# Convolution block, self-attention and top-one expert routing with capacity

A Trainium2 kernel in raw Bass, and a series of changes to it. Each change is traced through the code, then its result is given.

For each of four images the kernel runs a convolution block, attention over 4096 tokens in eight query groups of 512, and a layer norm whose logits choose one of eight experts per token; a final loop runs the experts. `stream` gives the tensor, vector, scalar and GPSIMD engines the same list of groups, so work for a neighbouring image is interleaved with the 16 attention steps of a group. Small products pass through a ring of two halves of `ps_a`: the tensor engine raises `a_full` per entry and the vector engine raises `a_used` when it has read one, both counted from a running `base`. `BANK` lists the uses of the single buffer `ps_m`, among them the transposes T0 to T7, which the scalar engine copies into `xT` in the "keys" group and elsewhere into two halves of `y` under `x2_full` and `x2_ready`. `finish` completes the last image after its "last" group.

## The inputs

The reference program's inputs, by name, type and shape:

~~~text
x: float32 [4, 64, 64, 64]
L0_tok_conv1_w: float32 [16, 64]
L0_tok_conv1_b: float32 [16]
L0_tok_bn_gamma: float32 [16]
L0_tok_bn_beta: float32 [16]
L0_tok_bn_mean: float32 [16]
L0_tok_bn_var: float32 [16]
L0_tok_conv2_w: float32 [9, 16]
L0_tok_conv2_b: float32 [9]
L0_attn_Wq: float32 [64, 64]
L0_attn_bq: float32 [64]
L0_attn_Wk: float32 [64, 64]
L0_attn_bk: float32 [64]
L0_attn_Wv: float32 [64, 64]
L0_attn_bv: float32 [64]
L0_attn_Wo: float32 [64, 64]
L0_attn_bo: float32 [64]
L0_ffn_gate_w: float32 [64, 8]
L0_ffn_gate_b: float32 [8]
L0_ffn_w1: float32 [8, 64, 256]
L0_ffn_b1: float32 [8, 256]
L0_ffn_w2: float32 [8, 256, 64]
L0_ffn_b2: float32 [8, 64]
~~~

## The kernel

This version passes the check below. Parts that the changes do not touch are left out, as marked.

~~~python
from contextlib import ExitStack
import numpy as np
import concourse.bass as bass
from concourse import mybir
F32 = mybir.dt.float32
F32R = mybir.dt.float32r
F16 = mybir.dt.float16
I32 = mybir.dt.int32
ALU = mybir.AluOpType
ACT = mybir.ActivationFunctionType
AX = mybir.AxisListType
P = 128
LN_EPS = 1e-5
BN_EPS = 1e-5
class Order:
    def __init__(self, eng, sem, base):
        self.eng, self.sem, self.base, self.n = eng, sem, base, 0
    def did(self, ins):
        ins.then_inc(self.sem, 1)
        self.n += 1
        return self.n
    def need(self, n):
        self.eng.wait_ge(self.sem, self.base + n)
    def then(self, ins):
        self.need(self.did(ins))
def tower(nc, x, conv1_w, conv1_b, bn_gamma, bn_beta, bn_mean, bn_var, conv2_w, conv2_b,
          Wq, bq, Wk, bk, Wv, bv, Wo, bo, gate_w, gate_b, w1, b1, w2, b2, out, slots_x):
    B, C, HH, WW = x.shape
    CR = conv1_w.shape[0]
    TAPS = conv2_w.shape[0]
    D = WW
    S = C * HH
    N = S // P
    RH = HH // 2
    E = gate_w.shape[1]
    F = w1.shape[2]
    CAP = -(-5 * B * S // (4 * E))
    GQ = 512
    G = S // GQ
    QT = GQ // P
    KC = S // 512
    STEPS = N // 2
    SCALE = float(D) ** -0.5
    LIFT = 8.0 * float(np.log(2.0)) / SCALE
    assert (B, C, HH, WW, CR, TAPS, E, F) == (4, 64, 64, 64, 16, 9, 8, 256)
    HALF = RH * WW
    PCH = HALF // 512
    FC = F // P
    CH = CAP // 512
    assert CH * 512 == CAP
    CENTER_FIRST = [4, 0, 1, 2, 3, 5, 6, 7, 8]
    FR = 20
    NOBODY = float(2 ** 20)
    LAG = 3
    PLAIN = ["", "", "", "aaa", "aaa", "aa", "a", "aaa", "aaa", "aaa", "aaa", "aaa", "aaa", "aaa", "aa", "", ""]
    RING = {
        "plain": PLAIN, "last": [""] * 17,
        "norm": ["", "", "", "", "aaa", "aa", "aaa", "aaaa", "aaaa", "aaaa", "", "aaaa", "aaaa", "", "aaaa", "", ""],
        "root": ["", "", "", "aaaa", "aaaa", "a", "a", "aaaa", "aaaa", "", "aa", "", "aaaa", "aaaa", "aaaa", "", ""],
        "taps": ["", "", "tt", "tt", "ttaa", "aaaa", "", "taa", "aaaa", "taa", "aaaa", "taaa", "aaaa", "aaa", "aaaa", "", ""],
        "keys": ["", "", "k", "a", "aak", "a", "a", "aaa", "k", "aaak", "aaak", "aaaa", "aak", "aaa", "ka", "aaak", "aaaaa"],
        "logits": ["", "", "", "", "aaal", "aaal", "aaal", "aaal", "aaaal", "aaaal", "aaaal", "aaaal", "aaaa", "", "", "", "c"],
    }
    BANK = {
        "plain": {0: "q", 5: "post"},
        "last": {5: "post"},
        "taps": {-1: "conv", 1: "q", 6: "post"},
        "keys": {-1: "T0", 1: "q", 3: "T1", 5: "post", 7: "T2", 8: "T3", 9: "T4", 10: "T5", 11: "T6", 12: "T7"},
        "logits": {0: "post", 1: "q", 3: "T0", 4: "T1", 5: "T2", 6: "T3", 7: "T4", 8: "T5", 9: "T6", 10: "T7"},
    }
    RP = 4
    R32 = 4
    XR = CH
    EARLY = 24
    CHOOSE = 13
    BANK["norm"] = BANK["root"] = BANK["plain"]
    with ExitStack() as ctx:
        ctx.enter_context(nc.allow_non_contiguous_dma(reason="small weights, loaded once"))
        def sb(name, shape, dt=F32):
            return ctx.enter_context(nc.sbuf_tensor(name, shape, dt))
        def psum(name, shape):
            return ctx.enter_context(nc.psum_tensor(name, shape, F32))
        def sem(name):
            return ctx.enter_context(nc.semaphore(name))
# ... lines 85 to 143 left out
        oT = sb("oT", [P, GQ])
        post = sb("post", [P, 2, QT])
        att = sb("att", [P, QT, D])
        lg = sb("lg", [P, N, E])
# ... lines 148 to 183 left out
        y_high = sem("y_high")
        y_ready = sem("y_ready")
        s_tap = sem("s_tap")
        s_ln1 = sem("s_ln1")
        s_ln2 = sem("s_ln2")
        s_cast = sem("s_cast")
        var_ready = sem("var_ready")
        sd_ready = sem("sd_ready")
        xn_ready = sem("xn_ready")
        xt_full = sem("xt_full")
        xt_ready = sem("xt_ready")
        kh_ready = sem("kh_ready")
        kl_ready = sem("kl_ready")
        xs_ready = sem("xs_ready")
        x2_split = sem("x2_split")
        x2_full = sem("x2_full")
        x2_ready = sem("x2_ready")
        h_free = sem("h_free")
        q_full = sem("q_full")
        qh_ready = sem("qh_ready")
        q_ready = sem("q_ready")
        a_full = sem("a_full")
        a_used = sem("a_used")
        max_ready = sem("max_ready")
        mrow_full = sem("mrow_full")
# ... lines 209 to 217 left out
        s_dve2 = sem("s_dve2")
        h_ready = sem("h_ready")
        lg_centred = sem("lg_centred")
        lg_exp = sem("lg_exp")
# ... lines 222 to 249 left out
        def wait_apart(eng, semaphore, value):
            eng.wait_ge(semaphore, value)
            eng.sem_inc(waits[eng.engine], 1)
        TAP_ENTRIES = PCH * TAPS
        KEY_ENTRIES = KC + QT * KC
        START = TAP_ENTRIES + KEY_ENTRIES
        START_K = [TAP_ENTRIES + (0 if c == 0 else 1 + (c - 1) * (QT + 1)) for c in range(KC)]
        START_A = [TAP_ENTRIES + min(2 + c * (QT + 1), KEY_ENTRIES - QT) for c in range(KC)]
        count = {kind: len("".join(RING[kind])) for kind in RING}
        ROUND = 4 * count["taps"] + count["norm"] + count["root"] + count["keys"] + count["logits"]
        assert count["plain"] == KC * QT and count["taps"] == KC * QT + TAPS
        assert count["keys"] == KEY_ENTRIES and count["logits"] == KC * QT + KC + 1
        def stream(eng, start, group, finish):
            start()
            group(0, 0, 0, "plain", START, True)
            with eng.Fori(0, B - 1) as b:
                base = START + count["plain"] + b * ROUND
                with eng.Fori(0, 2) as pair:
                    for i in range(2):
                        group(b, pair * 2 + i + 1, 1 - i, "taps",
                              base + pair * (2 * count["taps"]) + i * count["taps"], True)
                base = base + 4 * count["taps"]
                group(b, 5, 1, "norm", base, True)
                base = base + count["norm"]
                group(b, 6, 0, "root", base, True)
                base = base + count["root"]
                group(b, 7, 1, "keys", base, True)
                base = base + count["keys"]
                group(b + 1, 0, 0, "logits", base, True)
            base = START + count["plain"] + (B - 1) * ROUND
            with eng.Fori(0, 2) as pair:
                for i in range(2):
                    group(B - 1, pair * 2 + i + 1, 1 - i, "plain",
                          pair * (2 * count["plain"]) + (base + i * count["plain"]), False)
            group(B - 1, 5, 1, "norm", base + 4 * count["plain"], False)
            group(B - 1, 6, 0, "root", base + 5 * count["plain"], False)
            group(B - 1, 7, 1, "last", base + 6 * count["plain"], False)
            finish(base + 6 * count["plain"])
        def entries(kind, j):
            before_j = "".join(RING[kind][:j])
            for i, what in enumerate(RING[kind][j]):
                seen = before_j + RING[kind][j][:i]
                yield len(seen), what, seen.count(what)
        FILLS = E * CAP // (FR * P)
        N_CONST = 10 + 4 * 8 + 2 + 5
        ND1 = TAPS
        ND2 = 4
        ND3 = 31
        ND4 = 2 * 2 + 2 * CH * 5
        ROUNDS = B + 1
        block = ctx.enter_context(nc.Block())
        @block.sync
        def _(sp):
            for i, w in enumerate((Wq, Wk, Wv, Wo)):
                for t in range(2 if i < 2 else 1):
                    sp.dma_start(w_nat[:, i, t, :], w).then_inc(consts_in, 16)
            for dst, v in ((bq2, bq), (bk2, bk)):
# ... lines 307 to 327 left out
            def load_x(b):
                for half in range(2):
                    lo = 0 if half == 0 else RH - 1
                    sp.dma_start(
                        xh[half:P:2, 1 - half:RH + 2 - half, :],
# ... lines 333 to 337 left out
            def store_h(b):
                wait_apart(sp, h_ready, G * (b + 1))
                sp.dma_start(out[bass.ds(b, 1)].rearrange("a (p n) d -> p (a n) d", p=P),
                             h[:, bass.ds(b % 2 * N, N), :]).then_inc(stored, 16)
# ... lines 342 to 374 left out
        def _(pool):
# ... lines 376 to 402 left out
            PUT_AT = (2, 4, 6, 8, 10, 12)
            LATE_AT = (1, 2, 4, 6, 8, 10, 12, 14)
            def group(im, g, par, kind, base, more):
                t0 = (im * G + g) * STEPS
                for j in range(STEPS):
                    pool.wait_ge(ph_ready, t0 + j + 1)
                    pool.tensor_tensor(out=pl[:, j % RP, :], in0=p32[:, j % R32, :], in1=ph[:, j % RP, :],
                                       op=ALU.subtract).then_inc(pl_ready, 1)
                    if kind == "taps" or (kind == "plain" and not more):
                        if j == 0:
                            wait_apart(pool, put_ready, im + 1)
                            pool.tensor_copy(xw_now[:], xw[:, bass.ds((g - 1) * (EARLY // 4), EARLY // 4), :])
                            pool.tensor_copy(put_now[:], put_at[:, bass.ds((g - 1) * (EARLY // 4), EARLY // 4)]).then_inc(now_ready, 1)
                            wait_apart(pool, now_ready, im * 4 + g)
                        if j in PUT_AT:
                            n = PUT_AT.index(j)
                            put(put_now[:, n:n + 1], xw_now[:, n, :], put_done)
                        if j == STEPS - 1:
                            pool.wait_ge(put_done, (im * 4 + g) * (4 * EARLY))
                    if kind == "norm" and j in LATE_AT:
                        n = EARLY + LATE_AT.index(j)
                        put(put_at[:, n:n + 1], xw[:, n, :], put_late)
            def finish(base):
                wait_apart(pool, put_ready, B + 1)
                for n in range(N):
                    put(put_at[:, n:n + 1], xw[:, n, :], put_done if n < EARLY else put_late)
            stream(pool, lambda: None, group, finish)
            pool.wait_ge(stored, 16 * B)
            with pool.Fori(0, E // 2) as pair:
                for c in range(2 * CH):
                    k = pair * (2 * CH) + c
                    wait_apart(pool, ym_ready, k + 1)
                    for a in range(4):
                        pool.indirect_dma_start(out_rows, bass.IndirectOffsetOnAxis(ap=add_at[:, c % XR, a:a + 1], axis=0),
                                                ym[:, c % XR, a, :], None, bounds_check=B * S - 1, oob_is_err=False,
                                                compute_op=ALU.add).then_inc(y_out[c % XR], 16)
                    for done in ([c - 1] if c >= 1 else []) + ([c] if c == 2 * CH - 1 else []):
                        pool.wait_ge(y_out[done % XR], (pair * 2 + done // XR + 1) * 64)
                        pool.sem_inc(ym_free, 1)
# ... lines 442 to 444 left out
        def _(pe):
# ... lines 446 to 457 left out
            def ring_free(base, p):
                if p >= 2:
                    pe.wait_ge(a_used, base + p - 1)
            def a_product(base, p, par, a):
                ring_free(base, p)
# ... lines 463 to 471 left out
            def k_product(base, p, im, c):
                ring_free(base, p)
                pe.wait_ge(xt_ready, KC * im + c + 1)
                for part in range(2):
                    mm = pe.matmul(ps_a[:, p % 2, :], wk_p[:, part, :], xT[:, c * 512:(c + 1) * 512],
                                   start=(part == 0), stop=(part == 1))
                mm.then_inc(a_full, 1)
            def logits_product(base, p, im, c):
                ring_free(base, p)
                pe.wait_ge(x2_ready, KC * im + c + 1)
                for n in range(4):
                    mm = pe.matmul(ps_a[:, p % 2, n * 2 * E:(n + 1) * 2 * E], y[:, c % 2, n * P:(n + 1) * P], gw_p[:],
                                   start=True, stop=True)
                mm.then_inc(a_full, 1)
            def count_product(base, p, im):
                ring_free(base, p)
                pe.wait_ge(cp_ready, im + 1)
                pe.matmul(ps_a[:, p % 2, 0:E], before[:], cum[:, 1, N - 1, :], start=True, stop=False)
                pe.matmul(ps_a[:, p % 2, 0:E], ones[:], carry[:], start=False, stop=True).then_inc(a_full, 1)
            def conv_product(im, i):
                pe.wait_ge(x_in, 64 * (im + 1))
                pe.matmul(ps_m[:], w1bd[:], xc[:, bass.ds(i * 512, 512)], start=True, stop=True).then_inc(conv1, 1)
            def transposed(c, full):
                for n in range(4):
                    mm = pe.transpose(ps_m[:, n * P:(n + 1) * P],
                                      xhl[:, 4 * c + n, :, :].rearrange("p t d -> p (t d)"), ident[:])
                mm.then_inc(full, 1)
# ... lines 499 to 534 left out
                                   start=(j == 0 and i == 0 and part == 0), stop=(j == STEPS - 1 and i == 1 and part == 1))
                if part:
                    mm.then_inc(av_done, 1)
            def project(t):
                pe.wait_ge(live_in, t + 1)
                for qt in range(QT):
                    mm = pe.matmul(ps_m[:, qt * (D + 2):(qt + 1) * (D + 2)], oT[:, qt * P:(qt + 1) * P], wg[:],
                                   start=True, stop=True)
                mm.then_inc(post_full, 1)
            def bank(im, g, par, kind, j, before_it):
                what = BANK[kind][j]
                t = im * G + g
                if what == "conv":
                    pe.wait_ge(mrow_ready, t + 1)
                    conv_product(im + 1, g - 1)
                    return
                if before_it is None:
                    wait_apart(pe, mrow_ready, t + 1)
                elif before_it == "conv":
                    pe.wait_ge(y_ready, PCH * (im + 1) + g)
                elif before_it == "q":
                    wait_apart(pe, q_ready, t + 2)
                elif before_it == "post":
                    wait_apart(pe, h_ready, t)
                elif kind == "keys":
                    wait_apart(pe, xt_ready, KC * (im + 1) + int(before_it[1]) + 1)
                else:
                    wait_apart(pe, x2_ready, KC * (im - 1) + int(before_it[1]) + 1)
                if what == "q":
                    if kind == "keys":
                        pe.wait_ge(xt_ready, KC * (im + 1) + 1)
                    q_product(t + 1, 0 if kind == "keys" else g + 1)
                elif what == "post":
                    project(t - 1)
                elif kind == "keys":
                    if what == "T0":
                        wait_apart(pe, xn_ready, im + 2)
                    transposed(int(what[1]), xt_full)
                else:
                    if what in ("T0", "T6"):
                        wait_apart(pe, x2_split, 2 * (im - 1) + 1 + (what == "T6"))
                    transposed(int(what[1]), x2_full)
            def ring(im, g, par, kind, base, p, what, n):
                nxt = im + 1 if kind == "keys" else im
                if what == "a":
                    if n == 0:
                        pe.wait_ge(q_ready, im * G + g + 2)
                    if kind == "keys" and n % QT == 0:
                        pe.wait_ge(kh_ready, KC * nxt + n // QT + 1)
                    a_product(base, p, 1 - par, n)
                elif what == "t":
                    if n == 0:
                        pe.wait_ge(y_ready, PCH * (im + 1) + g)
                    tap_product(base, p, 1 - par, n)
                elif what == "k":
                    k_product(base, p, nxt, n)
                elif what == "l":
                    logits_product(base, p, im - 1, n)
                else:
                    count_product(base, p, im - 1)
            def group(im, g, par, kind, base, more):
                t0 = (im * G + g) * STEPS
                first = isinstance(g, int) and g == 0
                last_bank = None
                for j in range(STEPS):
                    if j >= LAG:
                        lagged = (t0, j - LAG)
                    else:
                        lagged = None if first else (t0 - STEPS, STEPS - LAG + j)
                    pe.wait_ge(ph_ready, t0 + j - 1) if j >= 2 or not (first and kind == "plain") else None
                    here = list(entries(kind, j))
                    if j == 0:
                        for n in range(2):
                            pe.matmul(ps_s[:, n, :], kh[:, n * P:(n + 1) * P], q1[:, par, :], start=True, stop=False)
                        pe.wait_ge(mrow_ready, im * G + g + 1)
                    for i in range(4):
                        if i < 2:
                            n = 2 * j + i
                            dst = ps_s[:, 2 * (j % 2) + i, :]
                            if j > 0:
                                pe.matmul(dst, kh[:, n * P:(n + 1) * P], q1[:, par, :], start=True, stop=False)
                            mm = pe.matmul(dst, kl[:, n * P:(n + 1) * P], q2[:, par, :], start=False, stop=True)
                            if i == 1:
                                mm.then_inc(s_full, 1)
                            if i == 1 and j == 0 and -1 in BANK[kind]:
                                bank(im, g, par, kind, -1, None)
                                last_bank = BANK[kind][-1]
                        elif lagged is not None:
                            if j == LAG and i == 2 and not first:
                                pe.wait_ge(oT_ready, im * G + g)
                            weigh(*lagged, i - 2, im if first else None)
                        if i == 1 and j in BANK[kind] and not (BANK[kind][j] == "post" and kind == "plain" and first):
                            bank(im, g, par, kind, j, last_bank)
                            last_bank = BANK[kind][j]
                        if i < len(here):
                            p, what, n = here[i]
                            ring(im, g, par, kind, base, p, what, n)
                    for p, what, n in here[4:]:
                        ring(im, g, par, kind, base, p, what, n)
                    if kind == "logits" and j == CHOOSE:
                        max_rows(im * G + g + 1)
                if kind == "keys":
                    here = list(entries(kind, STEPS))
                    for i in range(2 * LAG):
                        weigh(t0, STEPS - LAG + i // 2, i % 2)
                        if i < len(here):
                            p, what, n = here[i]
                            ring(im, g, par, kind, base, p, what, n)
                if kind not in ("last", "logits"):
                    max_rows(im * G + g + 1)
                if kind == "logits":
                    for p, what, n in entries(kind, STEPS):
                        ring(im, g, par, kind, base, p, what, n)
            def finish(base):
                t0 = (B * G - 1) * STEPS
                for i in range(2 * LAG):
                    weigh(t0, STEPS - LAG + i // 2, i % 2)
                pe.wait_ge(h_ready, B * G - 1)
                project(B * G - 1)
                for c in range(KC):
                    if c == 0:
                        pe.wait_ge(h_ready, B * G)
                        pe.wait_ge(x2_split, 2 * B - 1)
                    else:
                        pe.wait_ge(x2_ready, KC * (B - 1) + c)
                    if c == 6:
                        pe.wait_ge(x2_split, 2 * B)
                    transposed(c, x2_full)
                    if c >= 1:
                        logits_product(base, c - 1, B - 1, c - 1)
                logits_product(base, KC - 1, B - 1, KC - 1)
                count_product(base, KC, B - 1)
            stream(pe, start, group, finish)
            with pe.Fori(0, E // 2) as pair:
                def turn_in(c):
                    k = pair * (2 * CH) + c
                    wait_apart(pe, xmhl_ready, k + 1)
                    for i in range(4):
                        mm = pe.transpose(ps_a[:, c % 2, i * P:(i + 1) * P],
                                          xmhl[:, i, :, :].rearrange("p t d -> p (t d)"), ident[:])
                    mm.then_inc(xmT_full, 1)
                def hidden(c):
                    k = pair * (2 * CH) + c
                    if c % CH == 0:
# ... lines 679 to 710 left out
        def _(act):
# ... lines 712 to 721 left out
            def root(nth, a, b):
                act.wait_ge(var_ready, nth + 1)
                act.activation(sd[:, a:b], var[:, a:b], ACT.Sqrt).then_inc(sd_ready, 1)
            def take_xT(im, c):
                act.wait_ge(xt_full, im * KC + c + 1)
                act.activation(xT[:, c * 512:(c + 1) * 512], ps_m[:], ACT.Copy).then_inc(xt_ready, 1)
            def take_x2(im, c, base, places):
                if c >= 2:
                    wait_apart(act, a_full, base + places[c - 2] + 1)
                act.wait_ge(x2_full, im * KC + c + 1)
                act.activation(y[:, c % 2, :], ps_m[:], ACT.Copy).then_inc(x2_ready, 1)
            def take_k(im, base, p, c):
                act.wait_ge(a_full, base + p + 1)
# ... lines 735 to 740 left out
            def take_o(t):
                act.wait_ge(av_done, (t + 1) * STEPS)
                act.activation(oT[:], ps_o[:], ACT.Copy).then_inc(oT_ready, 1)
            def exp_logits(im):
                act.wait_ge(lg_centred, im + 1)
                act.activation(lg_e, lg[:], ACT.Exp).then_inc(lg_exp, 1)
# ... lines 747 to 754 left out
                    if c + 1 < KC:
                        take_xT(0, c + 1)
                    take_k(0, 0, START_K[c], c)
            def bank(im, g, par, kind, j, base):
                what = BANK[kind][j]
                if what == "conv":
                    relu(im + 1, g - 1, 1 - par)
                elif what == "q":
                    take_q(im * G + g + 1, 1 - par)
                elif what != "post" and kind == "keys":
                    take_xT(im + 1, int(what[1]))
                elif what != "post":
                    take_x2(im - 1, int(what[1]), base,
                            [p for jj in range(STEPS) for p, w, _ in entries(kind, jj) if w == "l"])
            def group(im, g, par, kind, base, more):
                t0 = (im * G + g) * STEPS
                first = isinstance(g, int) and g == 0
                for j in range(STEPS):
                    act.wait_ge(s_full, t0 + j + 1)
                    if j >= R32 or not (first and kind == "plain"):
                        act.wait_ge(pl_ready, t0 + j - R32 + 1)
                    act.activation(p32[:, j % R32, :], ps_s[:, 2 * (j % 2):2 * (j % 2) + 2, :], ACT.Exp, scale=SCALE)
                    if j == 0 and -1 in BANK[kind]:
                        bank(im, g, par, kind, -1, base)
                    if j >= RP or not (first and kind == "plain"):
                        act.wait_ge(av_done, t0 + j - RP + 1)
                    act.activation(ph[:, j % RP, :], ps_s[:, 2 * (j % 2):2 * (j % 2) + 2, :], ACT.Exp,
                                   scale=SCALE).then_inc(ph_ready, 1)
                    if j in BANK[kind]:
                        bank(im, g, par, kind, j, base)
                    for p, what, n in entries(kind, j):
                        if what == "k":
                            take_k(im + 1, base, p, n)
                    if j == LAG - 1 and not first:
                        take_o(im * G + g - 1)
                    if kind == "root" and j == 8:
                        root(2 * im + 1, 0 if more else N, N + 24)
                    if kind == "logits" and j == 4:
                        root(2 * im, N + 24, 2 * N)
                if kind == "keys":
                    for p, what, n in entries(kind, STEPS):
                        if what == "k":
                            take_k(im + 1, base, p, n)
                    take_o(im * G + g)
                if kind == "logits":
                    exp_logits(im - 1)
            def finish(base):
                take_o(B * G - 1)
                root(2 * B, N + 24, 2 * N)
                for c in range(KC):
                    take_x2(B - 1, c, base, list(range(KC)))
                exp_logits(B - 1)
            stream(act, start, group, finish)
            with act.Fori(0, E // 2) as pair:
                def take_xm(c):
                    act.wait_ge(xmT_full, pair * (2 * CH) + c + 1)
                    act.activation(xmT[:, c % 2, :], ps_a[:, c % 2, :], ACT.Copy).then_inc(xmT_ready, 1)
                take_xm(0)
                for c in range(2 * CH):
                    k = pair * (2 * CH) + c
                    e = pair * 2 + c // CH
                    if c + 1 < 2 * CH:
                        take_xm(c + 1)
# ... lines 818 to 825 left out
        def _(dve):
# ... lines 827 to 889 left out
            def ln_squares(order, which, n0, n1):
                v = ln_place(which, n0, n1)
                if which == 0:
                    scratch = xhl[:, n0:n1, 0, :]
                else:
                    scratch = tmp[:].rearrange("p a r w -> p (a r) w")[:, 0:n1 - n0, :]
                order.then(dve.tensor_tensor(scratch, v, v, ALU.mult))
# ... lines 897 to 909 left out
            def ln1(im, at):
                return Order(dve, s_ln1, im * ND_LN1 + at)
# ... lines 912 to 931 left out
            def tap(im, i, base, p, kk, entry_before=None):
# ... lines 933 to 941 left out
                if kk == 0:
                    dve.tensor_tensor(mine, wd, src, ALU.mult).then_inc(a_used, 1)
                else:
                    if kk == 2:
                        dve.wait_ge(y_ready, PCH * im + i + 1)
                    if kk >= 4:
                        Order(dve, s_tap, (im * PCH + i) * ND1 + 1).need(kk - 3)
                    dve.tensor_tensor(products[kk % 3][:, :, w0:w1_], wd, src, ALU.mult).then_inc(a_used, 1)
                if kk >= 2:
                    add_tap(im, i, kk - 1, entry_before)
# ... lines 952 to 957 left out
            def add_tap(im, i, kk, used):
                w0, w1_ = tap_columns(kk)
                mine = h[:, bass.ds(im % 2 * N + i * 8, 8), w0:w1_]
                order = Order(dve, s_tap, (im * PCH + i) * ND1 + 1 + kk - 1)
                dve.wait_ge(a_used, used)
                if kk >= 2:
                    order.need(0)
                order.did(dve.tensor_tensor(mine, mine, products[kk % 3][:, :, w0:w1_], ALU.add))
            def low_k(im, base, p, c):
                dve.wait_ge(kh_ready, KC * im + c + 1)
                dve.scalar_tensor_tensor(out=kl[0:D, c * 512:(c + 1) * 512], in0=ps_a[0:D, p % 2, :],
                                         scalar=bk2[0:D, :], in1=kh[0:D, c * 512:(c + 1) * 512].bitcast(F32),
                                         op0=ALU.add, op1=ALU.subtract).then_inc(a_used, 1)
            def reduce_a(base, p, a):
                dve.wait_ge(a_full, base + p + 1)
                dve.tensor_reduce(mx[:, a % QT, a // QT:a // QT + 1], ps_a[:, p % 2, :], AX.X, ALU.max).then_inc(a_used, 1)
            def whole_max(t, used):
                dve.wait_ge(a_used, used)
                dve.tensor_reduce(rowmax[:], mx[:], AX.X, ALU.max).then_inc(max_ready, 1)
            def take_max(t, par):
# ... lines 978 to 996 left out
            def residual(im, g):
                order = Order(dve, s_dve2, (im * G + g) * ND2)
                mine = h[:, bass.ds(im % 2 * N + g * QT, QT), :]
                dve.wait_ge(post_full, im * G + g + 1)
                got_o = ps_m[:, 0:QT * (D + 2)].rearrange("p (q d) -> p q d", d=D + 2)
                order.then(dve.reciprocal(post[:, 0, :], got_o[:, :, D:D + 1].rearrange("p q a -> p (q a)")))
                order.then(dve.tensor_tensor(post[:, 1, :], post[:, 0, :],
                                             got_o[:, :, D + 1:D + 2].rearrange("p q a -> p (q a)"), ALU.mult))
                order.then(dve.tensor_tensor(att[:], got_o[:, :, 0:D],
                                             post[:, 1, :].unsqueeze(2).to_broadcast([P, QT, D]), ALU.mult))
                order.then(dve.tensor_tensor(att[:], att[:], bo_all[:].unsqueeze(1).to_broadcast([P, QT, D]), ALU.add))
                dve.tensor_tensor(mine, mine, att[:], ALU.add).then_inc(h_ready, 1)
                assert order.n == ND2
                wait_apart(dve, h_ready, im * G + g + 1)
            def over_e(v):
                return v.unsqueeze(2).to_broadcast([P, N, E])
            def over_n(v):
                return v.unsqueeze(1).to_broadcast([P, N, E])
            def take_logits(base, p, c):
                wait_apart(dve, a_full, base + p + 1)
                dve.tensor_reduce(lg[:, 4 * c:4 * c + 4, :], ps_a[:, p % 2, 0:8 * E].rearrange("p (n t e) -> p n e t", e=E, t=2),
                                  AX.X, ALU.add).then_inc(a_used, 1)
            def choose(im):
                order = Order(dve, s_dve3, im * ND3)
                order.then(dve.tensor_tensor(lg[:], lg[:], over_n(gb_all[:]), ALU.add))
                order.then(dve.tensor_reduce(rt[:, 0, :], lg[:], AX.X, ALU.max))
                order.then(dve.tensor_tensor(oneh[:], lg[:], over_e(rt[:, 0, :]), ALU.is_equal))
                order.then(dve.tensor_tensor(oneh[:], oneh[:], over_n(e_down[:]), ALU.mult))
                order.then(dve.tensor_reduce(rt[:, 1, :], oneh[:], AX.X, ALU.max))
                dve.tensor_tensor(lg[:], lg[:], over_e(rt[:, 0, :]), ALU.subtract).then_inc(lg_centred, 1)
                order.then(dve.tensor_tensor(oneh[:], oneh[:], over_e(rt[:, 1, :]), ALU.is_equal))
                order.then(dve.tensor_copy(cum[:, 0, :, :], oneh[:]))
                src = 0
                for s in (1, 2, 4, 8, 16):
                    order.did(dve.tensor_copy(cum[:, 1 - src, 0:s, :], cum[:, src, 0:s, :]))
                    ins = dve.tensor_tensor(cum[:, 1 - src, s:N, :], cum[:, src, s:N, :], cum[:, src, 0:N - s, :], ALU.add)
                    src = 1 - src
                    if s < 16:
                        order.then(ins)
                    else:
                        ins.then_inc(cp_ready, 1)
                assert order.n == 16, order.n
            def places(im, base, p):
                order = Order(dve, s_dve3, im * ND3 + 16)
                wts = xw[:, :, D:D + 1].rearrange("p n a -> p (n a)")
                numbers = xw[:, :, D + 1:D + 2].rearrange("p n a -> p (n a)")
                wait_apart(dve, lg_exp, im + 1)
                order.then(dve.tensor_reduce(rt[:, 2, :], lg_e, AX.X, ALU.add))
                order.did(dve.reciprocal(rt[:, 3, :], rt[:, 2, :]))
                dve.wait_ge(a_full, base + p + 1)
                order.did(dve.tensor_tensor(carry[:], carry[:], cum[:, 1, N - 1, :], ALU.add))
                dve.tensor_copy(cbase[:], ps_a[:, p % 2, 0:E]).then_inc(a_used, 1)
                dve.wait_ge(a_used, base + p + 1)
                order.then(dve.tensor_tensor(cum[:, 0, :, :], cum[:, 1, :, :], over_n(cbase[:]), ALU.add))
                order.then(dve.tensor_tensor(cum[:, 0, :, :], cum[:, 0, :, :], oneh[:], ALU.mult))
                order.did(dve.tensor_reduce(rt[:, 4, :], cum[:, 0, :, :], AX.X, ALU.add))
                order.then(dve.tensor_tensor(oneh[:], oneh[:], over_n(e_base[:]), ALU.mult))
                order.then(dve.tensor_reduce(rt[:, 5, :], oneh[:], AX.X, ALU.add))
                order.then(dve.tensor_scalar(rt[:, 0, :], rt[:, 4, :], float(CAP), None, ALU.is_le))
                order.did(dve.tensor_tensor(wts, rt[:, 3, :], rt[:, 0, :], ALU.mult))
                order.did(dve.tensor_scalar(rt[:, 1, :], rt[:, 0, :], -4.0 * E * CAP, 4.0 * E * CAP, ALU.mult, ALU.add))
                order.did(dve.tensor_copy(numbers, token[:]))
                order.then(dve.tensor_scalar(rt[:, 2, :], rt[:, 4, :], -1.0, None, ALU.add))
                order.then(dve.tensor_tensor(rt[:, 2, :], rt[:, 2, :], rt[:, 5, :], ALU.add))
                order.did(dve.tensor_scalar(token[:], token[:], float(S), None, ALU.add))
                dve.tensor_tensor(put_at[:], rt[:, 2, :], rt[:, 1, :], ALU.add).then_inc(put_ready, 1)
                assert order.n == ND3 - 16, order.n
# ... lines 1064 to 1093 left out
            def between(im, g, par, kind, more, j):
# ... lines 1095 to 1124 left out
                elif kind == "keys":
# ... lines 1126 to 1134 left out
                    if j == 14:
                        ln_low(1, 0, 24, x2_split)
                elif kind == "last":
                    if j == 8:
                        ln_high(ln2(im, 14), 1, 0, 24)
                        ln_low(1, 0, 24, x2_split)
                elif kind == "logits":
                    if j == 2:
                        rest_var(im - 1)
                    if j == 6:
                        rest_scale(im - 1)
            def rest_var(im):
                wait_apart(dve, put_late, 16 * (N - EARLY) * (im + 1))
                ln_mean(ln2(im, 15), im, 1, 24, N)
                ln_centre(ln2(im, 17), im, 1, 24, N)
                ln_squares(ln2(im, 18), 1, 24, N)
                dve.sem_inc(var_ready, 1)
            def rest_scale(im):
                dve.wait_ge(sd_ready, 2 * im + 3)
                o = ln2(im, 21)
                ln_scale(o, 1, 24, N)
                ln_high(o, 1, 24, N)
                ln_low(1, 24, N, x2_split)
                assert 21 + o.n == ND_LN2, o.n
            def group(im, g, par, kind, base, more):
                t = im * G + g
                first = isinstance(g, int) and g == 0
                after = im + 1 if kind == "keys" else im
                q_at = {"plain": 0, "norm": 0, "root": 0, "taps": 3, "keys": 2, "logits": 1, "last": None}[kind]
                post_at = [j for j in BANK[kind] if BANK[kind][j] == "post"][0]
                if kind == "logits":
                    residual(im - 1, G - 1)
                if kind == "taps":
                    dve.wait_ge(h_free, im + 1)
                    low_y(im + 1, g - 1, 1 - par)
                tap_entry = [None]
                def ring(p, what, n):
                    if what == "a":
                        reduce_a(base, p, n)
                    elif what == "t":
                        tap_entry[0] = tap(im + 1, g - 1, base, p, n, tap_entry[0])
                    elif what == "k":
                        low_k(im + 1, base, p, n)
                    elif what == "l":
                        take_logits(base, p, n)
                for j in range(STEPS):
                    between(im, g, par, kind, more, j)
                    if kind == "logits" and j == CHOOSE:
                        whole_max(t + 1, base + count[kind] - 1)
                        choose(im - 1)
                        take_max(t + 1, 1 - par)
                        places(im - 1, base, count[kind] - 1)
                        return
                    if j == q_at:
                        low_q(t + 1, 1 - par)
                        if first:
                            new_live(t + 1, g + 1, 1 - par)
                    if j == LAG + 1 and not first:
                        mask_row(t - 1, 1 - par)
                    if j == post_at and not first:
                        residual(im, g - 1)
                        if kind != "last":
                            new_live(t + 1, 0 if kind == "keys" else g + 1, 1 - par)
                    for p, what, n in entries(kind, j):
                        ring(p, what, n)
                if kind == "keys":
                    for p, what, n in entries(kind, STEPS):
                        ring(p, what, n)
                    mask_row(t, par)
                if kind == "last":
                    return
                whole_max(t + 1, base + count[kind])
                take_max(t + 1, 1 - par)
                if kind == "keys":
                    dve.wait_ge(av_done, (t + 1) * STEPS)
                    cast_xs(im + 1, 3)
            def finish(base):
                mask_row(B * G - 1, 1)
                residual(B - 1, G - 1)
                rest_var(B - 1)
                rest_scale(B - 1)
                for c in range(KC):
                    take_logits(base, c, c)
                wait_apart(dve, a_used, base + KC)
                choose(B - 1)
                places(B - 1, base, KC)
            stream(dve, start, group, finish)
            with dve.Fori(0, E // 2) as pair:
                order = Order(dve, s_dve4, pair * ND4)
                def parts(c):
                    k = pair * (2 * CH) + c
                    wait_apart(dve, xm_in[c % XR], (pair * 2 + c // XR + 1) * 16)
                    if c >= 1:
                        wait_apart(dve, xmT_full, k)
                    order.then(dve.tensor_copy(xmhl[:, :, 0, :].bitcast(F32R), xm[:, c % XR, :, 0:D]))
                    dve.tensor_tensor(xmhl[:, :, 1, :].bitcast(F32R), xm[:, c % XR, :, 0:D], xmhl[:, :, 0, :],
                                      ALU.subtract).then_inc(xmhl_ready, 1)
                def to_add(c):
# ... lines 1233 to 1242 left out
                    order.did(dve.tensor_scalar(yscr, rows, 1e4, -1e4, ALU.min, ALU.max))
                    last = order.did(dve.tensor_scalar(bad, rows, 0.0, 0.0, ALU.mult, ALU.not_equal))
                    wait_apart(dve, s_dve4, order.base + last)
                    dve.copy_predicated(out=rows, mask=bad, data=yscr).then_inc(ym_ready, 1)
                def weights(which):
# ... lines 1248 to 1270 left out
_INS = ['x', 'L0_tok_conv1_w', 'L0_tok_conv1_b', 'L0_tok_bn_gamma', 'L0_tok_bn_beta', 'L0_tok_bn_mean',
# ... lines 1272 to 1274 left out
def kernel(**inputs):
# ... lines 1276 to 1279 left out
    for name in _INS:
        a = np.ascontiguousarray(inputs[name])
        arrays[f"in_{name}"] = a
        args.append(nc.dram_tensor(f"in_{name}", a.shape, mybir.dt.from_np(a.dtype), kind="ExternalInput").ap())
    b, c, hh, ww = inputs['x'].shape
    slots = -(-5 * b * c * hh // 4)
    args.append(nc.dram_tensor("out_0", (b, c * hh, ww), F32, kind="ExternalOutput").ap())
    args.append(nc.dram_tensor("slots_x", (slots, ww + 2), F32).ap())
# ... lines 1288 to 1291 left out
~~~

## The check

Each version is built for the chip and then run in the instruction-level simulator with its race detector on. The run must end, and the outputs must be finite and agree with the reference within bounds. A version can fail by a data race (a PSUM bank conflict among them), a semaphore race, a deadlock, NaN or inf, wrong values, a read of memory that it has not written, or a refusal by the build. The simulator fills memory that was never written with NaN and refuses most reads of bytes that still belong to an earlier tile.

## Change 1, to the kernel above

~~~diff
--- before.py
+++ after.py
@@ -801,8 +801,8 @@
             def finish(base):
                 take_o(B * G - 1)
                 root(2 * B, N + 24, 2 * N)
-                for c in range(KC):
-                    take_x2(B - 1, c, base, list(range(KC)))
+                for c in (KC - 2, KC - 1):
+                    take_x2(B - 1, c, base - count["last"], list(range(KC - 2)))
                 exp_logits(B - 1)
             stream(act, start, group, finish)
             with act.Fori(0, E // 2) as pair:
@@ -1213,11 +1213,11 @@
                 residual(B - 1, G - 1)
                 rest_var(B - 1)
                 rest_scale(B - 1)
-                for c in range(KC):
-                    take_logits(base, c, c)
-                wait_apart(dve, a_used, base + KC)
+                take_logits(base, 0, KC - 2)
+                take_logits(base, 1, KC - 1)
+                wait_apart(dve, a_used, base + 2)
                 choose(B - 1)
-                places(B - 1, base, KC)
+                places(B - 1, base, 2)
             stream(dve, start, group, finish)
             with dve.Fori(0, E // 2) as pair:
                 order = Order(dve, s_dve4, pair * ND4)
~~~

The change makes `finish` on the scalar and vector engines take only chunks `KC - 2` and `KC - 1`, has the vector engine read ring places 0 to 2, and leaves the tensor engine's `finish` as it was. Two things are to be checked: whether every `x2_full` and `x2_ready` wait in the two `finish` functions can be met, and whether the places that `take_logits` and `places` read in `ps_a` match those `logits_product` and `count_product` fill.

On the tensor engine `finish` transposes chunk 0, raising `x2_full` to 25. At `c = 1` it waits at `pe.wait_ge(x2_ready, KC * (B - 1) + c)` for 25. Three "logits" groups of eight copies have brought `x2_ready` to 24, and the scalar engine's first `take_x2` in `finish` is now for chunk 6. That `take_x2` begins with a wait for `a_full` at `base + places[c - 2] + 1`. The base is 76 + 32 + 3·309 + 6·32 = 1227 and `count["last"]` is 0, so it awaits 1232 while `a_full` stands at 1227.

The next increment of `a_full` belongs to `logits_product(base, c - 1, B - 1, c - 1)`, which stands behind the tensor engine's wait for 25. The tensor engine waits for a copy, the scalar engine for five products, and the vector engine's `take_logits(base, 0, KC - 2)` for `a_full` 1228. The circle is closed.

The places disagree as well: place 0 is filled from chunk 0 but read as chunk 6, and the count goes to place 8 while `places` reads place 2. The waits stop everything before any such product is issued.

Verdict: it deadlocks.

Result: the version deadlocked.

~~~text
DeadlockException: Deadlock detected!
simulate(): machine quiescent with 40 timeline(s) still parked — deadlock:
  core 0 I-11185: parked on SemWait { wait: SyncWait { sync_type: semaphore, id: 131, ant_name: Some("a_full"), wait_mode: sem_ge_imm, wait_value: Some(1228), wait_reg: None }, receive_overhead_ns: 11 }
  core 0 I-1266: parked on SemWait { wait: SyncWait { sync_type: semaphore, id: 150, ant_name: Some("put_ready"), wait_mode: sem_ge_imm, wait_value: Some(5), wait_reg: None }, receive_overhead_ns: 8 }
  core 0 I-195: parked on SemWait { wait: SyncWait { sync_type: semaphore, id: 152, ant_name: Some("put_done"), wait_mode: sem_ge_imm, wait_value: Some(1920), wait_reg: None }, receive_overhead_ns: 0 }
[cut]
~~~

## Change 2, to the kernel above

~~~diff
--- before.py
+++ after.py
@@ -54,7 +54,7 @@
     LAG = 3
     PLAIN = ["", "", "", "aaa", "aaa", "aa", "a", "aaa", "aaa", "aaa", "aaa", "aaa", "aaa", "aaa", "aa", "", ""]
     RING = {
-        "plain": PLAIN, "last": [""] * 17,
+        "plain": PLAIN, "last": [""] * 10 + ["l"] * 6 + [""],
         "norm": ["", "", "", "", "aaa", "aa", "aaa", "aaaa", "aaaa", "aaaa", "", "aaaa", "aaaa", "", "aaaa", "", ""],
         "root": ["", "", "", "aaaa", "aaaa", "a", "a", "aaaa", "aaaa", "", "aa", "", "aaaa", "aaaa", "aaaa", "", ""],
         "taps": ["", "", "tt", "tt", "ttaa", "aaaa", "", "taa", "aaaa", "taa", "aaaa", "taaa", "aaaa", "aaa", "aaaa", "", ""],
@@ -193,7 +193,6 @@
         xt_full = sem("xt_full")
         xt_ready = sem("xt_ready")
         kh_ready = sem("kh_ready")
-        kl_ready = sem("kl_ready")
         xs_ready = sem("xs_ready")
         x2_split = sem("x2_split")
         x2_full = sem("x2_full")
@@ -284,7 +283,7 @@
             group(B - 1, 5, 1, "norm", base + 4 * count["plain"], False)
             group(B - 1, 6, 0, "root", base + 5 * count["plain"], False)
             group(B - 1, 7, 1, "last", base + 6 * count["plain"], False)
-            finish(base + 6 * count["plain"])
+            finish(base + 6 * count["plain"] + count["last"])
         def entries(kind, j):
             before_j = "".join(RING[kind][:j])
             for i, what in enumerate(RING[kind][j]):
~~~

The change gives the "last" group six "l" ring entries, adds `count["last"]` to the base passed to `finish`, and deletes the semaphore `kl_ready`. Two things are to be checked: whether everything those six entries put in `lg` is replaced by the last image's logits before `choose` reads it, and whether `a_full` and `a_used` match the shifted base at every wait in `finish`.

In the "last" group `im` is 3, so entry n runs `logits_product(base, p, im - 1, n)` and awaits `x2_ready` 17 to 22, which already stands at 24. It multiplies what image 2 left in `y`, and `take_logits` stores that in chunks 0 to 5 of `lg`. Image 2 is done with `lg`, since its `places` waited for `lg_exp` 3. `finish` rewrites all eight chunks, and `choose` follows a wait for `a_used` 1241 = 1227 + 6 + 8, which counts every write. Only image 3's logits reach it.

The six entries lift both semaphores from 1227 to 1233, the new base. Product p then raises `a_full` to 1234 + p, `ring_free` awaits 1232 + p, and `places` awaits 1242 after eight chunks and the count. Products 0 and 1 follow `h_ready` 32, which `residual` raises behind the six reductions on a queue the Trainium skill's page "PSUM — Partial Sum Buffer" calls strict FIFO.

The first copy into `y` awaits `x2_full` 25, from a transpose behind the six products. `low_k` announces `kl` through `a_used`, not `kl_ready`.

Verdict: it passes the check.

Result: the version passed the check.

## Change 3, on top of change 2

~~~diff
--- before.py
+++ after.py
@@ -63,7 +63,7 @@
     }
     BANK = {
         "plain": {0: "q", 5: "post"},
-        "last": {5: "post"},
+        "last": {5: "post", 9: "T0", 10: "T1", 11: "T2", 12: "T3", 13: "T4", 14: "T5"},
         "taps": {-1: "conv", 1: "q", 6: "post"},
         "keys": {-1: "T0", 1: "q", 3: "T1", 5: "post", 7: "T2", 8: "T3", 9: "T4", 10: "T5", 11: "T6", 12: "T7"},
         "logits": {0: "post", 1: "q", 3: "T0", 4: "T1", 5: "T2", 6: "T3", 7: "T4", 8: "T5", 9: "T6", 10: "T7"},
@@ -543,6 +543,7 @@
             def bank(im, g, par, kind, j, before_it):
                 what = BANK[kind][j]
                 t = im * G + g
+                owner = im - 1 if kind == "logits" else im
                 if what == "conv":
                     pe.wait_ge(mrow_ready, t + 1)
                     conv_product(im + 1, g - 1)
@@ -571,7 +572,7 @@
                     transposed(int(what[1]), xt_full)
                 else:
                     if what in ("T0", "T6"):
-                        wait_apart(pe, x2_split, 2 * (im - 1) + 1 + (what == "T6"))
+                        wait_apart(pe, x2_split, 2 * owner + 1 + (what == "T6"))
                     transposed(int(what[1]), x2_full)
             def ring(im, g, par, kind, base, p, what, n):
                 nxt = im + 1 if kind == "keys" else im
@@ -588,7 +589,7 @@
                 elif what == "k":
                     k_product(base, p, nxt, n)
                 elif what == "l":
-                    logits_product(base, p, im - 1, n)
+                    logits_product(base, p, im if kind == "last" else im - 1, n)
                 else:
                     count_product(base, p, im - 1)
             def group(im, g, par, kind, base, more):
@@ -650,19 +651,16 @@
                     weigh(t0, STEPS - LAG + i // 2, i % 2)
                 pe.wait_ge(h_ready, B * G - 1)
                 project(B * G - 1)
-                for c in range(KC):
-                    if c == 0:
-                        pe.wait_ge(h_ready, B * G)
-                        pe.wait_ge(x2_split, 2 * B - 1)
-                    else:
-                        pe.wait_ge(x2_ready, KC * (B - 1) + c)
-                    if c == 6:
-                        pe.wait_ge(x2_split, 2 * B)
+                pe.wait_ge(a_used, base)
+                pe.wait_ge(h_ready, B * G)
+                pe.wait_ge(x2_split, 2 * B)
+                for c in (KC - 2, KC - 1):
+                    pe.wait_ge(x2_ready, KC * (B - 1) + c)
                     transposed(c, x2_full)
-                    if c >= 1:
-                        logits_product(base, c - 1, B - 1, c - 1)
-                logits_product(base, KC - 1, B - 1, KC - 1)
-                count_product(base, KC, B - 1)
+                    if c == KC - 1:
+                        logits_product(base, 0, B - 1, c - 1)
+                logits_product(base, 1, B - 1, KC - 1)
+                count_product(base, 2, B - 1)
             stream(pe, start, group, finish)
             with pe.Fori(0, E // 2) as pair:
                 def turn_in(c):
@@ -763,7 +761,7 @@
                 elif what != "post" and kind == "keys":
                     take_xT(im + 1, int(what[1]))
                 elif what != "post":
-                    take_x2(im - 1, int(what[1]), base,
+                    take_x2(im - 1 if kind == "logits" else im, int(what[1]), base,
                             [p for jj in range(STEPS) for p, w, _ in entries(kind, jj) if w == "l"])
             def group(im, g, par, kind, base, more):
                 t0 = (im * G + g) * STEPS
@@ -800,8 +798,8 @@
             def finish(base):
                 take_o(B * G - 1)
                 root(2 * B, N + 24, 2 * N)
-                for c in range(KC):
-                    take_x2(B - 1, c, base, list(range(KC)))
+                for c in (KC - 2, KC - 1):
+                    take_x2(B - 1, c, base - count["last"], list(range(KC - 2)))
                 exp_logits(B - 1)
             stream(act, start, group, finish)
             with act.Fori(0, E // 2) as pair:
@@ -1212,11 +1210,11 @@
                 residual(B - 1, G - 1)
                 rest_var(B - 1)
                 rest_scale(B - 1)
-                for c in range(KC):
-                    take_logits(base, c, c)
-                wait_apart(dve, a_used, base + KC)
+                take_logits(base, 0, KC - 2)
+                take_logits(base, 1, KC - 1)
+                wait_apart(dve, a_used, base + 2)
                 choose(B - 1)
-                places(B - 1, base, KC)
+                places(B - 1, base, 2)
             stream(dve, start, group, finish)
             with dve.Fori(0, E // 2) as pair:
                 order = Order(dve, s_dve4, pair * ND4)
~~~

The change moves the last image's transposes T0 to T5 and their logits products into the "last" group, leaving `finish` two chunks and the count. Two things are to be checked: whether each of T1 to T5 writes `ps_m` only after `take_x2` has copied the previous chunk out, and whether `finish` reuses halves of `ps_a` and `y` only after their earlier readers are done.

In the "last" group the wait in `bank` before T1 to T5 computes `KC * (im - 1) + int(before_it[1]) + 1`, 17 to 21, while `x2_ready` is already 24; it orders nothing. At j = 10 + k, however, ring entry k is issued at `i` = 0 and the bank use T(k+1) at `i` = 1. That entry's `logits_product` now has `im` = 3 and waits for `x2_ready` 25 + k, which `take_x2` raises after copying chunk k out of `ps_m`. Each transpose therefore follows the copy of its predecessor. Entry 5 at j = 15 likewise waits for 30, the copy of chunk 5, before `project` in `finish` writes `ps_m`.

In `finish` the base is 1233, and `pe.wait_ge(a_used, base)` shows all six reductions done, so both halves of `ps_a` are free. Chunks 6 and 7 take places 0 and 1. The count takes place 2 after `a_used` 1234, when half 0 has been read, and `places` reads place 2.

The scalar engine writes chunk 6 into `y` half 0 after `a_full` 1227 + 4 + 1 = 1232, the product of chunk 4, and chunk 7 into half 1 after 1233, the product of chunk 5. Both counts are complete when the "last" group ends.

Verdict: it passes the check.

Result: the version passed the check.

## Change 4, on top of change 3

~~~diff
--- before.py
+++ after.py
@@ -559,7 +559,7 @@
                 elif kind == "keys":
                     wait_apart(pe, xt_ready, KC * (im + 1) + int(before_it[1]) + 1)
                 else:
-                    wait_apart(pe, x2_ready, KC * (im - 1) + int(before_it[1]) + 1)
+                    wait_apart(pe, x2_ready, KC * owner + int(before_it[1]) + 1)
                 if what == "q":
                     if kind == "keys":
                         pe.wait_ge(xt_ready, KC * (im + 1) + 1)
~~~

The change replaces `im - 1` by `owner` in the `x2_ready` wait that `bank` makes before it reuses `ps_m` after a transpose. Two things are to be checked: whether `take_x2` can raise `x2_ready` to the awaited count in the "last" group without itself waiting on later tensor-engine work, and whether the awaited count in the "logits" group still names the chunk last written to `ps_m`.

In the "last" group `owner` is 3, so T(c+1) at j = 10 + c awaits `x2_ready` 25 + c. `take_x2` for chunk c raises it in the scalar engine's step 9 + c. That step needs `s_full` for step 9 + c, issued just before T(c), and `av_done` through step 5 + c, weighed by the tensor engine at j = 8 + c. For c of 2 or more it also needs `a_full` 1227 + c - 1, the product of chunk c - 2, issued at j = 8 + c. All of these precede T(c+1). Entry c of the ring, issued at `i` = 0 of the same step, has moreover already waited for 25 + c, so the bank wait at `i` = 1 adds no dependency.

In the "logits" group `owner` is `im - 1`, so the count is still `KC * (im - 1)` plus the chunk number plus one. `before_it` is the preceding bank use, for example "T5" ahead of T6, and `x2_ready` enters the group at `KC * (im - 1)` with one increment per copy. The count therefore names the chunk that last filled `ps_m`.

Verdict: it passes the check.

Result: the version passed the check.
